# A change to a kernel

A Trainium2 kernel in raw Bass. Each change is traced through the code before it is run; then its result is given, and at the end why.

## The inputs

The reference program's inputs, by name, type and shape:

~~~text
x: float32 [8, 256, 128]
ctx_1024: float32 [8, 64, 128]
L0_attn_W_Q: float32 [16, 64, 128]
L0_attn_W_K: float32 [16, 64, 128]
L0_attn_W_V: float32 [16, 64, 128]
L0_attn_W_O: float32 [16, 128, 64]
L0_xattn_Wq: float32 [128, 128]
L0_xattn_bq: float32 [128]
L0_xattn_Wk: float32 [128, 128]
L0_xattn_bk: float32 [128]
L0_xattn_Wv: float32 [128, 128]
L0_xattn_bv: float32 [128]
L0_xattn_Wo: float32 [128, 128]
L0_xattn_bo: float32 [128]
L0_ffn_router_w: float32 [128, 14]
L0_ffn_rms_w: float32 [14, 128]
L0_ffn_w1: float32 [14, 128, 256]
L0_ffn_w2: float32 [14, 256, 128]
L0_ffn_rms_w_s: float32 [2, 128]
L0_ffn_w1_s: float32 [2, 128, 256]
L0_ffn_w2_s: float32 [2, 256, 128]
L1_attn_W_q: float32 [512, 128]
L1_attn_W_k: float32 [512, 128]
L1_attn_W_v: float32 [128, 128]
L1_attn_W_alpha_w: float32 [512, 128]
L1_attn_W_alpha_b: float32 [512]
L1_attn_W_o: float32 [128, 128]
L1_xattn_Wq: float32 [128, 128]
L1_ffn_router_w: float32 [64, 128]
L1_ffn_e_bias: float32 [64]
L1_ffn_Wg: float32 [64, 128, 64]
L1_ffn_Wu: float32 [64, 128, 64]
L1_ffn_Wd: float32 [64, 64, 128]
L1_ffn_SWg: float32 [128, 128]
L1_ffn_SWu: float32 [128, 128]
L1_ffn_SWd: float32 [128, 128]
~~~

## The kernel

This version passes the check below. Parts that the changes do not touch are left out, as marked.

~~~python
import math
from contextlib import ExitStack
import numpy as np
import concourse.bass as bass
from concourse import mybir
from concourse.alu_op_type import AluOpType as ALU
ACT = mybir.ActivationFunctionType
AX = mybir.AxisListType
F32 = mybir.dt.float32
F32R = mybir.dt.float32r
I32 = mybir.dt.int32
U32 = mybir.dt.uint32
ds = bass.ds
B, S, D = 8, 256, 128
N = B * S
T = N // 128
# ... lines 17 to 23 left out
H1 = 8
# ... lines 25 to 30 left out
LN_EPS, RMS_EPS, EPS = 1e-5, 1.1920929e-07, 1e-8
BIG = 1e30
def decoder_program(nc, a, out):
    CTX_PE = {"ck_ready": 1, "cv_ready": 2, "kn_ready": 3, "gt_ready": 4, "g2_ready": 5, "ke_ready": 6, "ve_ready": 7, "kk_ready": 8}
    CTX_ACT = {"ck_exp": 1, "wq_hi": 2, "g2_done": 10, "ke_done": 11, "ve_done": 12, "kk_done": 13}
# ... lines 36 to 81 left out
    def sem(name):
        name = COUNTS_ON[name][0] if name in COUNTS_ON else name
        if name not in sems:
            sems[name] = ctx.enter_context(nc.semaphore(name))
        return sems[name]
    def on(name, n):
        return COUNTS_ON[name][1] + n
    def sb(name, shape, dt=F32, scope=ctx):
        return scope.enter_context(nc.sbuf_tensor(name, shape, dt))
    with ctx:
        PS = ctx.enter_context(nc.psum_tensor("PS", [128, 8 * CH], F32))
        def bank(n, w=CH, k=1):
            return PS[:, n * CH:n * CH + (k - 1) * CH + w]
        Xp = sb("Xp", [128, (B + 1) * S])
        X = Xp[:, S:].rearrange("p (t d) -> p t d", d=D)
        XTh = sb("XTh", [128, N], F32R)
        XTl = sb("XTl", [128, N], F32R)
        ident = sb("ident", [128, 128])
# ... lines 100 to 104 left out
        st = sb("st", [128, T, 6])
        mv = sb("mv", [128, T, 2])
        rs = sb("rs", [128, T])
        nm = sb("nm", [128, T])
        nb = sb("nb", [128, T])
# ... lines 110 to 124 left out
        wdh = sb("wdh", [128, 3 * CH + 128], F32R)
        wdl = sb("wdl", [128, 3 * CH + 128], F32R)
        abias = sb("abias", [1, CH])
        abr = sb("abr", [128, CH], F32R)
        onesr = sb("onesr", [128, 128], F32R)
# ... lines 130 to 233 left out
        sd = ExitStack()
        VP = sb("VP", [128, N], F32, sd)
        AB = [sb(f"AB{q}", [32, 2, S], F32, sd) for q in range(2)]
        mb = sb("mb", [32, S + 1], F32, sd)
        db = sb("db", [32, S + 1], F32, sd)
        EE = sb("EE", [32, 2, S], F32, sd)
        rd = sb("rd", [32, S], F32, sd)
        wu = [sb(f"wu{q}", [32, 2, S], F32, sd) for q in range(2)]
# ... lines 242 to 248 stand in the diff
        LNP = sb("LNP", [128, 2, 128], F32, sd)
        VS = sb("VS", [128, S], F32, sd)
        R = H1 * S
        sd1 = ExitStack()
        QS = sb("QS", [128, 2, CH], F32, sd1)
        PRZ = sb("PRZ", [128, 2, 2, CH], F32, sd1)
        ZA = sb("ZA", [128, 2, CH], F32, sd1)
# ... lines 256 to 258 left out
        gb = [sb(f"gb{k}", [128, R], F32, sd) for k in range(2)]
        rb = [sb(f"rb{k}", [128, R], F32, sd) for k in range(2)]
        Wb = [sb(f"Wb{k}", [128, R], F32, sd) for k in range(2)]
        r0b = [sb(f"r0b{k}", [128, R], F32, sd) for k in range(2)]
        dfb = [sb(f"dfb{k}", [128, R], F32, sd) for k in range(2)]
        sd.close()
# ... lines 265 to 313 left out
        decay = nc.dram_tensor("decay", (B * H1, S), F32, kind="Internal").ap()
# ... lines 315 to 331 left out
        def bias(n, w):
# ... lines 333 to 344 left out
        def ln_stats(dve, n, c, src=None):
            for t in tiles(c):
                dve.bn_stats(st[:, t, :], src(t) if src else X[:, t, :]).then_inc(sem("ln_st"), 1)
            for t in tiles(c):
                dve.wait_ge(sem("ln_st"), T * n + t + 1)
                last = dve.bn_aggr(mv[:, t, :], st[:, t, :])
# ... lines 351 to 356 left out
        def ln_factors(pool, n, c):
            cc, k = slice(2 * c, 2 * c + 2) if n == 2 else slice(4 * c, 4 * c + 4), turn(n, c)
            pool.wait_ge(sem("ln_mv"), k + 1)
            pool.tensor_tensor(rs[:, cc], ms[:, cc], neghalf[:, cc], ALU.pow).then_inc(sem("ln_factor"), 1)
            pool.wait_ge(sem("ln_factor"), 2 * k + 1)
            pool.tensor_tensor(nb[:, cc], nm[:, cc], rs[:, cc], ALU.mult).then_inc(sem("ln_factor"), 1)
        def ln_norm(act, n, c, src=None):
            act.wait_ge(sem("ln_factor"), 2 * turn(n, c) + 2)
            for t in tiles(c):
                act.activation(X[:, t, :], src(t) if src else X[:, t, :], ACT.Identity, scale=rs[:, t:t + 1],
                               bias=nb[:, t:t + 1]).then_inc(sem("ln_x"), 1)
        def ln_transpose(pe, n, c, src=None, ready=None):
            for t in tiles(c):
                pe.wait_ge(sem(ready or "ln_x"), t + 1 if ready else T * n + t + 1)
                last = pe.transpose(ln_bank(n, c)[:, t % 4 * 128:t % 4 * 128 + 128], (src or X)[:, t, :], ident[:, :])
# ... lines 372 to 374 left out
        def ln_hi(act, n, c):
            act.wait_ge(sem("ln_T"), turn(n, c) + 1)
            act.activation(XTh[:, c * CH:c * CH + CH], ln_bank(n, c), ACT.Copy).then_inc(sem("ln_hi"), 1)
        def ln_lo(dve, n, c):
# ... lines 379 to 386 stand in the diff
        def half(x, h):
            return x[:, h * HALF:h * HALF + HALF]
        def later(x, h):
# ... lines 390 to 403 left out
        def _(sp):
# ... lines 405 to 413 left out
            sp.dma_start(X, a["x"]).then_inc(sem("x_in"), 16)
            sp.dma_start(wr_in[:, :], a["wr0"]).then_inc(sem("wr_in"), 16)
            for name, dst in (("wd", wd_in), ("abias", abias), ("wo1", wo1), ("wqe", wqe), ("wr1", wr1_in),
                              ("ebias", ebias), ("wsh", wsh)):
                sp.dma_start(dst[tuple([slice(None)] * len(dst.shape))], a[name]).then_inc(sem("l1_in"), 16)
# ... lines 419 to 462 left out
            for g in range(1, B):
# ... lines 464 to 467 left out
                sp.dma_start(Wb[g % 2][:, :].rearrange("p (h t) -> p h t", h=H1),
                             by_batch[g:g + 1, :, :].to_broadcast([128, H1, S])).then_inc(sem(f"decay_in{g % 2}"), 16)
# ... lines 470 to 501 left out
                sp.wait_ge(sem("ln_x"), 5 * T + 4 * c + 4)
# ... lines 503 to 505 left out
        def _(pool):
            pool.memset(ident[:, :], 0.0).then_inc(sem("zeroed"), 1)
# ... lines 508 to 542 left out
            def split_rest(i, m, raw, w):
                pool.wait_ge(sem("w_rounded"), i * SPLITS + m + 1)
                pool.tensor_tensor(WS[m % 2][:, w:2 * w], raw, WS[m % 2][:, 0:w].bitcast(F32), ALU.subtract).then_inc(sem("split_done"), 1)
# ... lines 546 to 582 left out
            pool.affine_select(out=below[:, :], in_=below[:, :], compare_op=ALU.is_ge, fill=0.0,
# ... lines 584 to 588 left out
            for c in range(NC_):
                cc = slice(4 * c, 4 * c + 4)
                ln_factors(pool, 1, c)
                pool.tensor_tensor(ms[:, cc], mv[:, cc, 1], rs[:, cc], ALU.mult).then_inc(sem("rms"), 1)
                pool.wait_ge(sem("rms"), 4 * c + 1)
                pool.tensor_tensor(ms[:, cc], ms[:, cc], rs[:, cc], ALU.mult).then_inc(sem("rms"), 1)
# ... lines 595 to 614 left out
            for b in range(1, B):
                rows_back(b)
                if b == 2:
                    pool.memset(mb[:, 0:1], -BIG).then_inc(sem("d_init"), 1)
# ... lines 619 to 625 stand in the diff
                if g in (5, 7):
                    ln_factors(pool, 3, (g - 5) // 2)
                d, f, r0 = dfb[g % 2], gb[g % 2], r0b[g % 2]
                for h in range(2):
# ... lines 630 to 667 left out
            def shared_rest(c):
# ... lines 669 to 671 left out
                pool.tensor_tensor(FHL[:, c % 2, :], FH[:, c % 2, :], FHH[:, c % 2, :].bitcast(F32), ALU.subtract).then_inc(sem("sh_hl"), 1)
# ... lines 673 to 692 left out
            for h, tt in enumerate(halves):
                pool.wait_ge(sem("f_hi"), h + 1)
                pool.tensor_tensor(GI1[:, tt, 64:128], FM[:, tt, :], GI1[:, tt, 0:64].bitcast(F32), ALU.subtract).then_inc(sem("gates_split"), 1)
# ... lines 696 to 698 left out
        def _(act):
            def fold_high(n):
                act.wait_ge(sem("fold"), n + 1)
                dst = (NVh if n < 4 else Mh)[:, n % 4 * CH:n % 4 * CH + CH]
                act.activation(dst, fold_bank(n), ACT.Copy, scale=1.0 if n < 4 else -1.0 / math.sqrt(DH)).then_inc(sem("fold_hi"), 1)
# ... lines 704 to 706 left out
            act.activation(ce[:, :, :], ck[:, :, :], ACT.Exp).then_inc(sem("ctx_act"), 1)
            act.activation(wqh[:, :], wx[:, 3, :], ACT.Copy).then_inc(sem("ctx_act"), 1)
            for n in range(4, 8):
                fold_high(n)
            def split_x(b, slot):
                act.activation(xh[slot][:, :], xall[:, ds(b * S, S)] if not isinstance(b, int) else xall[:, b * S:b * S + S],
                               ACT.Copy).then_inc(sem("xh_done"), 1)
# ... lines 714 to 718 left out
            for b in range(B):
                src = bank(2 + b % 2)[:, b // 2 * 128:b // 2 * 128 + 128]
                act.activation(G2[:, b, :], src, ACT.Copy, scale=kn[:, b:b + 1]).then_inc(sem("ctx_act"), 1)
            def exps(g, k):
                par, slot = (k - 1) % 2, (k - 1) % 4
                for q in range(4):
                    c, w = piece(q)
                    act.wait_ge(sem("masked"), g * 4 + q + 1)
                    last = act.activation(P[:, slot, c:c + w], P[:, slot, c:c + w], ACT.Exp, scale=-1.0,
                                          bias=mn[:, par, q:q + 1], accum_out=ls[:, par, q:q + 1])
                last.then_inc(sem("exp_done"), 1)
            with act.Fori(0, B // 2) as i:
                for k in range(STEPS):
                    g = i * STEPS + k
                    act.wait_ge(sem("u_ready"), g + 1)
                    act.activation(Uh[:, :], UB, ACT.Copy).then_inc(sem("u_hi"), 1)
# ... lines 735 to 737 left out
                    act.activation(VO[:, t, 4 * q4:4 * q4 + 4, :], UB, ACT.Copy).then_inc(sem("vo_done"), 1)
# ... lines 739 to 741 left out
            in_turn(lambda c: ln_norm(act, 0, c), lambda c: ln_hi(act, 0, c), 1)
            for c in range(NC_):
                act.wait_ge(sem("q_pe"), c + 1)
                act.activation(EQ[:, c * CH:c * CH + CH], bank(4 + c), ACT.Exp, bias=bq[:, 0:1]).then_inc(sem("q_act"), 1)
            for c in range(NC_):
                act.wait_ge(sem("q_pe"), NC_ + c + 1)
                act.activation(RQ[:, c * CH:c * CH + CH], bank(c), ACT.Ln, scale=float(DX)).then_inc(sem("q_act"), 1)
            for c in range(NC_):
                act.wait_ge(sem("q_act"), NC_ + c + 1)
                act.activation(RQ[:, c * CH:c * CH + CH], RQ[:, c * CH:c * CH + CH], ACT.Exp, scale=-0.5).then_inc(sem("q_act"), 1)
            def norm_and_scale(c):
                ln_norm(act, 1, c)
                act.wait_ge(sem("rms"), 4 * c + 4)
                for t in tiles(c):
                    act.wait_ge(sem("ln_x"), T + t + 1)
                    act.activation(XS[:, t, :], X[:, t, :], ACT.Copy, scale=rs2[:, t:t + 1]).then_inc(sem("xs_done"), 1)
            def scaled_T(c):
                act.wait_ge(sem("ln_T"), NC_ + c + 1)
                act.activation(XTs[:, c * CH:c * CH + CH], bank(c), ACT.Copy).then_inc(sem("ln_hi"), 1)
# ... lines 761 to 775 left out
            def slot_out(j):
# ... lines 777 to 779 left out
                act.activation(Y[j % RING][:, :], slot_y, ACT.Copy, scale=gslot[:, j:j + 1]).then_inc(sem("yt_done"), 1)
            for i in range(NT + 3):
                if i < NC_:
                    act.wait_ge(sem("down_done"), 16)
                    act.activation(OT[:, i * CH:i * CH + CH], bank(i), ACT.Copy).then_inc(sem("sums_out"), 1)
# ... lines 785 to 790 left out
            act.wait_ge(sem("ctx_pe"), CTX_PE["ke_ready"])
            act.activation(kTe[:, :], bank(4), ACT.Copy).then_inc(sem("ctx_act"), 1)
            act.wait_ge(sem("ctx_pe"), CTX_PE["ve_ready"])
# ... lines 794 to 800 stand in the diff
                               ACT.Copy).then_inc(sem("dsel_done"), 1)
# ... lines 802 to 817 stand in the diff
                act.activation(ZA[:, p, :], bank(6 + p), ACT.Abs).then_inc(sem("z_abs"), 1)
# ... lines 819 to 824 stand in the diff
                act.wait_ge(sem("z_prod"), 8 * q + 8)
                act.activation(LNP[:, q, :], PROD[:, q, :, :, :, :].rearrange("p r s b h -> p (r s b h)"), ACT.Ln).then_inc(sem("z_ln"), 1)
            def decay_in(q, src):
                act.wait_ge(sem("ab_T"), q + 1)
                act.activation(AB[q][:, :, :], src[0:32, :].rearrange("p (n t) -> p n t", n=2), ACT.Copy).then_inc(sem("ab_in"), 1)
# ... lines 830 to 832 left out
            def decay_high(q):
                act.wait_ge(sem("wu_ready"), q + 1)
                act.activation(WUr[q][0:32, :, :], wu[q][:, :, :], ACT.Copy).then_inc(sem("wu_hi"), 1)
            def first_weights(h):
                act.wait_ge(sem("w_bc"), h + 1)
                act.activation(half(Wb[0], h), FW, ACT.Copy).then_inc(sem("w0_out"), 1)
            pair_norm(0)
# ... lines 840 to 863 stand in the diff
                act.activation(X[:, 2 * b:2 * b + 2, :], y_bank(b).rearrange("p (t d) -> p t d", t=2), ACT.Copy).then_inc(sem("y_out"), 1)
            log_products(1)
            act.wait_ge(sem("signed_done"), 2)
            for g in range(B):
# ... lines 868 to 873 left out
                for h in range(2):
                    act.wait_ge(sem("scan1_done"), 2 * g + h + 1)
                    act.activation(later(gb[g % 2], h), later(r0b[g % 2], h), ACT.Sign, bias=tiny[:, 0:1]).then_inc(sem("sgn_done"), 1)
# ... lines 877 to 883 left out
                if g == 0:
                    decay_in(1, bank(3))
# ... lines 886 to 890 left out
            for c in range(NC_):
                act.wait_ge(sem("ln_T"), turn(3, c) + 1)
                act.activation(XTf[:, c * CH:c * CH + CH], bank(c), ACT.Copy).then_inc(sem("ln_hi"), 1)
# ... lines 894 to 896 left out
            for c in range(NC_):
                act.wait_ge(sem("e_pe"), c + 1)
                act.activation(PE_T[:, c * CH:c * CH + CH], bank(c)[0:64, :], ACT.Copy).then_inc(sem("e_act"), 1)
            in_turn(lambda c: ln_norm(act, 4, c), lambda c: ln_hi(act, 4, c), 1)
            for c in range(NC_):
                act.wait_ge(sem("router_T"), c + 1)
                act.activation(FL[:, c * CH:c * CH + CH], bank(4 + c)[0:64, :], ACT.Copy).then_inc(sem("router_out"), 1)
                if c % 2:
                    h = c // 2
                    act.wait_ge(sem("logits_T"), NC_ + h + 1)
                    act.activation(SCo[:, 8 * h:8 * h + 8, :], bank(4 + h).rearrange("p (t e) -> p t e", e=E1), ACT.Exp,
                                   scale=-1.0).then_inc(sem("f_exp"), 1)
            for c in range(NC_):
# ... lines 910 to 913 left out
                for k in EARLY[c]:
# ... lines 915 to 919 left out
                    act.activation(U4[:, k % 4, :], bank(5), ACT.Copy).then_inc(sem("ft_done"), 1)
# ... lines 921 to 923 left out
                act.activation(FHH[:, c % 2, :], FH[:, c % 2, :], ACT.Copy).then_inc(sem("sh_hh"), 1)
            for h in range(2):
                act.wait_ge(sem("f_step"), F_STEPS - 1 + h)
                act.activation(GI1[:, 8 * h:8 * h + 8, 0:64], FM[:, 8 * h:8 * h + 8, :], ACT.Copy).then_inc(sem("f_hi"), 1)
            for c in range(NC_):
                act.wait_ge(sem("gates_T"), c + 1)
                act.activation(SELT1[:, c * CH:c * CH + CH], bank(4 + c), ACT.Copy).then_inc(sem("gates_out"), 1)
            for c in range(NC_):
                act.wait_ge(sem("gates_T"), NC_ + c + 1)
                act.activation(FL[:, c * CH:c * CH + CH], bank(4 + c % 3)[0:64, :], ACT.Copy).then_inc(sem("coef_T"), 1)
            def round_f(U, k):
                act.wait_ge(sem("fh_done"), U + 1)
                act.activation(FHH[:, (k - 1) % 4, :], FH[:, (k - 1) % 4, :], ACT.Copy).then_inc(sem("fhh_done"), 1)
# ... lines 937 to 948 left out
            for c in range(NC_):
                act.activation(OT1[:, c * CH:c * CH + CH], bank(c), ACT.Copy).then_inc(sem("sums_out"), 1)
# ... lines 951 to 953 left out
        def _(dve):
            dve.wait_ge(sem("consts"), 7)
            dve.memset(sel2[:, 64:72].bitcast(F32), 0.0)
            dve.tensor_tensor(sel2[:, 0:64], ident[:, 0:64], ident[:, 64:128], ALU.add).then_inc(sem("sel2_done"), 1)
            dve.tensor_reduce(halfones[:, :], ident[:, :].rearrange("p (a c) -> p a c", a=2), AX.X, ALU.add).then_inc(sem("halves"), 1)
            by_head = lambda n: bank(n).rearrange("p (a d) -> p a d", a=4)
            def fold_rest(n):
# ... lines 961 to 963 left out
                dve.scalar_tensor_tensor(lo[:, cols], fold_bank(n), 1.0 if n < 4 else -1.0 / math.sqrt(DH),
                                         hi[:, cols].bitcast(F32), ALU.mult, ALU.subtract).then_inc(sem("fold_lo"), 1)
# ... lines 966 to 968 left out
            dve.tensor_tensor(ck[:, :, :], by_head(0), bias(0, 4), ALU.add).then_inc(sem("ctx_dve"), 1)
            dve.wait_ge(sem("ctx_act"), CTX_ACT["ck_exp"])
# ... lines 971 to 974 left out
            dve.tensor_tensor(cv[:, :, :], by_head(1), bias(1, 4), ALU.add).then_inc(sem("ctx_dve"), 1)
# ... lines 976 to 991 left out
            dve.wait_ge(sem("ctx_act"), CTX_ACT["wq_hi"])
# ... lines 993 to 998 left out
            dve.wait_ge(sem("ctx_act"), CTX_ACT["g2_done"])
            dve.memset(bank(2, CH, 2), 0.0).then_inc(sem("s_ready"), 1)
            dve.wait_ge(sem("x_in"), 16)
            def mask_and_max(g, k):
# ... lines 1003 to 1005 left out
                for q in range(4):
                    c, w = piece(q)
                    dve.tensor_tensor_reduce(out=P[:, slot, c:c + w], in0=scores(par, q), in1=cmask[:, 256 - w:256],
                                             scale=1.0, scalar=3e38, op0=ALU.add, op1=ALU.min,
# ... lines 1010 to 1167 left out
            def gates_step(n):
# ... lines 1169 to 1187 left out
                elif n == 6:
                    after_last()
                    done(dve.tensor_reduce(lm[:, :], Lg[:, :, :], AX.X, ALU.add))
# ... lines 1191 to 1199 left out
                else:
# ... lines 1201 to 1206 left out
                    else:
                        done(dve.tensor_reduce(gAB[:, s, :], eqE[:, :, :], AX.X, ALU.add))
# ... lines 1209 to 1237 left out
            dve.tensor_tensor(sel32[:, :], ident[0:64, 0:32], ident[0:64, 32:64], ALU.add).then_inc(sem("sel32_done"), 1)
            def pair_stats(b):
                if b:
                    dve.wait_ge(sem("y_sum"), b)
                else:
                    x = X[:, 0:2, :]
                    dve.wait_ge(sem("ya_in0"), on("ya_in0", 64))
                    dve.tensor_tensor(x, x, GA[:, 0:2, :], ALU.add).then_inc(sem("first_sum"), 1)
                    dve.wait_ge(sem("first_sum"), 1)
# ... lines 1247 to 1253 stand in the diff
                last.then_inc(sem("ln_ag"), 1)
                ln_shift(dve, turn(2, b), slice(2 * b, 2 * b + 2))
# ... lines 1256 to 1277 stand in the diff
                dve.wait_ge(sem("d_init"), 2)
                dve.tensor_tensor_scan(mb[:, 1:], av, bv, -BIG, ALU.add, ALU.max).then_inc(sem("r_step"), 1)
                dve.wait_ge(sem("r_step"), 5 * q + 1)
                dve.tensor_tensor(EE[:, 0, :], av, mb[:, 0:S], ALU.add).then_inc(sem("r_step"), 1)
                dve.tensor_tensor(EE[:, 1, :], bv, mb[:, 1:], ALU.subtract)
                dve.wait_ge(sem("r_step"), 5 * q + 2)
                dve.tensor_tensor(EE[:, 0, :], EE[:, 0, :], mb[:, 1:], ALU.subtract).then_inc(sem("ea_arg"), 1)
            def decay_weights(q):
                dve.wait_ge(sem("e_ab"), q + 1)
                dve.tensor_tensor_scan(db[:, 1:], EE[:, 0, :], EE[:, 1, :], 0.0, ALU.mult, ALU.add).then_inc(sem("r_step"), 1)
                dve.wait_ge(sem("r_step"), 5 * q + 3)
                dve.reciprocal(rd[:, :], db[:, 1:]).then_inc(sem("r_step"), 1)
                dve.tensor_tensor(EE[:, 0, :], EE[:, 0, :], db[:, 0:S], ALU.mult).then_inc(sem("r_step"), 1)
                dve.wait_ge(sem("r_step"), 5 * q + 5)
                dve.tensor_tensor(wu[q][:, :, :], EE[:, :, :], rd[:, :].rearrange("p (o t) -> p o t", o=1).to_broadcast([32, 2, S]),
                                  ALU.mult).then_inc(sem("wu_ready"), 1)
            def decay_low(q):
                dve.wait_ge(sem("wu_hi"), q + 1)
                dve.tensor_tensor(WUr[q][32:64, :, :], wu[q][:, :, :], WUr[q][0:32, :, :].bitcast(F32), ALU.subtract).then_inc(sem("wu_done"), 1)
            pair_stats(0)
# ... lines 1298 to 1323 stand in the diff
                    v = VP[:, g * S:g * S + S].rearrange("p (o t) -> p o t", o=1).to_broadcast([128, 4, S])
                    q = state_input(h).rearrange("p (h t) -> p h t", h=4)
                    dve.tensor_tensor(q, q, v, ALU.mult).then_inc(sem("qr_done"), 1)
            def first_scan(g):
# ... lines 1328 to 1330 left out
                if g:
                    dve.wait_ge(sem(f"decay_in{g % 2}"), (g + 1) // 2 * 16)
# ... lines 1333 to 1349 left out
            def state_stats(b):
                dve.wait_ge(sem("y_out"), b + 1)
                for t in (2 * b, 2 * b + 1):
                    dve.bn_stats(st[:, t, :], X[:, t, :]).then_inc(sem("ln_st"), 1)
                for t in (2 * b, 2 * b + 1):
                    dve.wait_ge(sem("ln_st"), 3 * T + t + 1)
                    last = dve.bn_aggr(mv[:, t, :], st[:, t, :])
                if b % 2:
                    last.then_inc(sem("ln_ag"), 1)
                    ln_shift(dve, turn(3, b // 2), slice(2 * b - 2, 2 * b + 2))
# ... lines 1360 to 1365 stand in the diff
                    state_stats(g - 3)
                for h in range(2):
                    state_diff(g, h)
                    if g:
                        floor_scan(g - 1, h)
                if g == 1:
                    decay_weights(1)
                if g == 2:
                    decay_low(1)
# ... lines 1375 to 1378 left out
            def masked_scores(h):
# ... lines 1380 to 1382 left out
                dve.tensor_tensor(sev[:, :, 0, :], sc_[:, :, 0, :], cmask[:, 128:192].rearrange("p (o s) -> p o s", o=1)
                                  .to_broadcast([128, B // 2, SC]), ALU.subtract).then_inc(sem("es_step"), 1)
                dve.tensor_copy(sev[:, :, 1, :], sc_[:, :, 1, :]).then_inc(sem("es_step"), 1)
            def row_reduce(h, after, op):
                tt = slice(8 * h, 8 * h + 8)
                dve.wait_ge(sem("es_step"), after)
                dve.tensor_reduce(em[:, tt], SE[:, tt, :], AX.X, op).then_inc(sem("es_step"), 1)
            def less_maximum(h, after):
                tt = slice(8 * h, 8 * h + 8)
                dve.wait_ge(sem("es_step"), after)
                dve.tensor_tensor(SE[:, tt, :], SE[:, tt, :], em[:, tt].rearrange("p (t o) -> p t o", o=1).to_broadcast([128, 8, SC]),
                                  ALU.subtract).then_inc(sem("es_step"), 1)
# ... lines 1395 to 1411 left out
            for c in range(NC_):
                ln_lo(dve, 4, c)
# ... lines 1414 to 1474 left out
            def rest_f(U, k):
                dve.wait_ge(sem("fhh_done"), U + 1)
                dve.tensor_tensor(FHL[:, (k - 1) % 4, :], FH[:, (k - 1) % 4, :], FHH[:, (k - 1) % 4, :].bitcast(F32),
                                  ALU.subtract).then_inc(sem("fhl_done"), 1)
# ... lines 1479 to 1503 left out
        def _(pe):
            def mm3(dst, l, r, start=True, stop=True, skip=False):
                pe.matmul(dst, l[0], r[0], start=start, stop=False, skip_group_check=skip)
                pe.matmul(dst, l[0], r[1], start=False, stop=False, skip_group_check=skip)
                return pe.matmul(dst, l[1], r[0], start=False, stop=stop, skip_group_check=skip)
# ... lines 1509 to 1523 left out
            for n in range(2):
                for p in range(4):
                    dst = bank(n)[:, p * 128:p * 128 + 128]
# ... lines 1527 to 1604 left out
                pe.wait_ge(sem("ln_lo"), c + 1)
# ... lines 1606 to 1611 left out
            for c in range(NC_):
                pe.wait_ge(sem("q_done"), c + 1)
                for t in tiles(c):
                    dst = bank(4 + c)[:, t % 4 * 128:t % 4 * 128 + 128]
# ... lines 1616 to 1618 left out
                pe.wait_ge(sem("ln_hi"), NC_ + c + 1)
# ... lines 1620 to 1666 left out
            def gather_T(j):
# ... lines 1668 to 1672 left out
                pe.transpose(slot_xT, XG[j % RING][:, :], ident[:, :]).then_inc(sem("xt_ready"), 1)
# ... lines 1674 to 1680 left out
            def hidden_T(j):
# ... lines 1682 to 1684 left out
                pe.transpose(slot_hT[:, 0:128], hS[j % 2][:, 0:128], ident[:, :])
                pe.transpose(slot_hT[:, 128:256], hS[j % 2][:, 128:256], ident[:, :]).then_inc(sem("ht_ready"), 1)
# ... lines 1687 to 1702 left out
            for i in range(NT + 3):
# ... lines 1704 to 1713 left out
                if 2 <= i < 2 + NC_:
                    pe.wait_ge(sem("sums_out"), i - 1)
                    for t in tiles(i - 2):
                        last = pe.transpose(bank(i - 2)[:, t % 4 * 128:t % 4 * 128 + 128], OT[:, t * 128:t * 128 + 128], ident[:, :])
# ... lines 1718 to 1727 left out
            last.then_inc(sem("ctx_pe"), 1)
            pe.wait_ge(sem("ctx_act"), CTX_ACT["ke_done"])
            pe.wait_ge(sem("hs_done"), on("hs_done", NT))
            pe.matmul(bank(5), wqe[:, 1, :], kTe[:, :], start=True, stop=True).then_inc(sem("ctx_pe"), 1)
# ... lines 1732 to 1794 stand in the diff
                if g in (0, 4):
                    pe.wait_ge(sem("wu_done"), g // 4 + 1)
                if g:
# ... lines 1798 to 1812 left out
            def states_product(g):
# ... lines 1814 to 1816 left out
                for r in range(2):
                    y = y_bank(g)[:, r * 128:r * 128 + 128]
                    pe.matmul(y, ident[:, :], X[:, 2 * g + r, :], start=r == 0, stop=False, skip_group_check=True)
                    for h in range(H1):
# ... lines 1821 to 1823 left out
            def floors_product(g):
                pe.wait_ge(sem("scan2_done"), 2 * g + 2)
                for r in range(2):
                    y = y_bank(g)[:, r * 128:r * 128 + 128]
                    for h in range(H1):
# ... lines 1829 to 1847 stand in the diff
                    weights_out(g - 1, 0)
                    states_product(g - 1)
                if g + 1 < B:
# ... lines 1851 to 1865 left out
            def context_scores(c):
                pe.wait_ge(sem("ln_hi"), turn(3, c) + 1)
# ... lines 1868 to 1873 left out
            for t in range(T):
                pe.wait_ge(sem("e_prob"), t // 8 + 1)
                last = pe.transpose(bank(t // 4)[0:64, t % 4 * 128:t % 4 * 128 + 128], SE[:, t, :], ident[:, :])
# ... lines 1877 to 1884 left out
            def router_logits(c):
                cc = slice(c * CH, c * CH + CH)
                pe.wait_ge(sem("ln_lo"), NC_ + B + c + 1)
                mm3(bank(4 + c), (wr1h[:, :], wr1l[:, :]), (XTh[:, cc], XTl[:, cc])).then_inc(sem("router_T"), 1)
            def logits_by_token(h):
                pe.wait_ge(sem("router_out"), 2 * h + 2)
                for t in range(8 * h, 8 * h + 8):
                    last = pe.transpose(bank(4 + h)[:, t % 8 * E1:t % 8 * E1 + E1], FL[:, t * 128:t * 128 + 128], ident[0:64, 0:64])
# ... lines 1893 to 1899 left out
            def shared_down(c):
                pe.wait_ge(sem("sh_hl"), on("sh_hl", c + 1))
                mm3(bank(c), (wshh[:, 256:384], wshl[:, 256:384]), (FHH[:, c % 2, :], FHL[:, c % 2, :]),
                    start=False, skip=True).then_inc(sem("sh_down"), 1)
            def gate_product(k):
                s, c = k // 4 % 4, k % 4
                return (W3h[s][:, 0:128], W3l[s][:, 0:128]), (XTh[:, c * CH:c * CH + CH], XTl[:, c * CH:c * CH + CH])
            def up_product(k):
                s, c = k // 4 % 4, k % 4
                return (W3h[s][:, 128:256], W3l[s][:, 128:256]), (XTh[:, c * CH:c * CH + CH], XTl[:, c * CH:c * CH + CH])
            def early_unit(k):
# ... lines 1911 to 1914 left out
                mm3(bank(4), *gate_product(k)).then_inc(sem("g_ready"), 1)
                pe.wait_ge(sem("ft_done"), k + 2)
                mm3(bank(5), *up_product(k)).then_inc(sem("fu_ready"), 1)
            for c in range(NC_):
# ... lines 1919 to 1921 left out
                mm3(bank(6), (wshh[:, 0:128], wshl[:, 0:128]), (XTh[:, cc], XTl[:, cc])).then_inc(sem("sh_g"), 1)
                if c:
                    pe.wait_ge(sem("sh_h"), on("sh_h", c))
                mm3(bank(7), (wshh[:, 128:256], wshl[:, 128:256]), (XTh[:, cc], XTl[:, cc])).then_inc(sem("sh_u"), 1)
# ... lines 1926 to 2022 left out
~~~

## The check

Each version is built for the chip and then run in the instruction-level simulator with its race detector on. The run must end, and the outputs must be finite and agree with the reference within bounds. A version can fail by a data race, a semaphore race, a deadlock, NaN or inf, wrong values, a read of memory that it has not written, or a refusal by the build. The simulator fills memory that was never written with NaN and refuses most reads of bytes that still belong to an earlier tile.

## Change 1, to the kernel above

~~~diff
--- before.py
+++ after.py
@@ -242,7 +242,6 @@
         WUr = [sb(f"WUr{q}", [64, 2, S], F32R, sd) for q in range(2)]
         dsel = [sb(f"dsel{k}", [64, H1, 128], F32R, sd) for k in range(4)]
         sel32 = sb("sel32", [64, 32], F32, sd)
-        nident = sb("nident", [128, 128], F32, sd)
         kTe = sb("kTe", [128, B * SC], F32, sd)
         ABs = sb("ABs", [128, 2, 2, 2, 4, H1], F32, sd)
         PROD = sb("PROD", [128, 2, 2, 2, 4, H1], F32, sd)
@@ -379,8 +378,11 @@
             dve.wait_ge(sem("ln_hi"), turn(n, c) + 1)
             dve.tensor_tensor(XTl[:, c * CH:c * CH + CH], ln_bank(n, c), XTh[:, c * CH:c * CH + CH].bitcast(F32),
                               ALU.subtract).then_inc(sem("ln_lo"), 1)
-        def pair_bank(b, t=None):
-            return bank(b % 2, S) if t is None else bank(b % 2)[:, t % 2 * 128:t % 2 * 128 + 128]
+        def part(x, t):
+            return x[:, t % 2 * 128:t % 2 * 128 + 128]
+        def sum2(b):
+            return bank(b % 2, S)
+        XT2, QB = bank(5, S), bank(4)
         def pair(b):
             return range(2 * b, 2 * b + 2)
         HALF = H1 // 2 * S
@@ -619,7 +621,7 @@
                     pool.memset(db[:, 0:1], 0.0).then_inc(sem("d_init"), 1)
                 ln_factors(pool, 2, b - 1)
             ln_factors(pool, 2, B - 1)
-            pool.wait_ge(sem("z_prod"), T)
+            pool.wait_ge(sem("b_sum"), T)
             for k in range(2):
                 pool.memset(gb[k][:, :].rearrange("p (h t) -> p h t", h=H1)[:, :, 0:1], 0.0).then_inc(sem("signed_done"), 1)
             for g in range(B):
@@ -794,7 +796,6 @@
             act.activation(vE[:, :, :], bank(6, CH, 2)[0:64, :].rearrange("p (b d) -> p b d", b=B), ACT.Copy).then_inc(sem("ctx_act"), 1)
             act.wait_ge(sem("ctx_pe"), CTX_PE["kk_ready"])
             act.activation(KK[:, :], bank(5), ACT.Copy, scale=1.0 / math.sqrt(D)).then_inc(sem("ctx_act"), 1)
-            act.activation(nident[:, :], ident[:, :], ACT.Copy, scale=-1.0).then_inc(sem("dsel_done"), 1)
             act.wait_ge(sem("sel32_done"), 1)
             for b in range(4):
                 act.activation(dsel[b][:, :, :], sel32[:, 8 * b:8 * b + 8].rearrange("p (h o) -> p h o", o=1).to_broadcast([64, H1, 128]),
@@ -802,16 +803,12 @@
             def pair_norm(b):
                 act.wait_ge(sem("ln_factor"), 2 * turn(2, b) + 2)
                 for t in pair(b):
-                    act.activation(X[:, t, :], pair_bank(b, t) if b else X[:, t, :], ACT.Identity, scale=rs[:, t:t + 1], bias=nb[:, t:t + 1]).then_inc(sem("ln_x"), 1)
+                    act.activation(X[:, t, :], part(sum2(b), t) if b else X[:, t, :], ACT.Identity, scale=rs[:, t:t + 1], bias=nb[:, t:t + 1]).then_inc(sem("ln_x"), 1)
             def pair_hi(b):
                 act.wait_ge(sem("ln_T"), turn(2, b) + 1)
-                act.activation(XTh[:, b * S:b * S + S], pair_bank(b), ACT.Copy).then_inc(sem("ln_hi"), 1)
+                act.activation(XTh[:, b * S:b * S + S], XT2, ACT.Copy).then_inc(sem("ln_hi"), 1)
             def query_and_decay(t):
                 p = t % 2
-                act.wait_ge(sem("dq_ready"), t + 1)
-                if t >= 2:
-                    act.wait_ge(sem("pr_done"), t - 1)
-                act.activation(QS[:, p, :], bank(4 + p), ACT.Copy, scale=1.0 / math.sqrt(64)).then_inc(sem("qs_done"), 1)
                 act.wait_ge(sem("dz_ready"), t + 1)
                 if t >= 2:
                     act.wait_ge(sem("z_prod"), t - 1)
@@ -819,6 +816,8 @@
                 if t >= 2:
                     act.wait_ge(sem("b_sum"), t - 1)
                 act.activation(PRZ[:, p, 1, :], bank(6 + p), ACT.Relu).then_inc(sem("z_pos"), 1)
+                act.wait_ge(sem("dq_ready"), t + 1)
+                act.activation(QS[:, p, :], QB, ACT.Copy, scale=1.0 / math.sqrt(64)).then_inc(sem("qs_done"), 1)
                 act.wait_ge(sem("z_abs"), t + 1)
                 act.activation(ZA[:, p, :], ZA[:, p, :], ACT.Sigmoid).then_inc(sem("z_sig"), 1)
             def log_products(q):
@@ -840,24 +839,26 @@
             pair_hi(0)
             query_and_decay(0)
             pair_norm(1)
+            pair_hi(1)
             query_and_decay(1)
-            pair_hi(1)
+            pair_norm(2)
             for b in range(1, B):
                 query_and_decay(2 * b)
+                if b + 1 < B:
+                    pair_hi(b + 1)
+                if b == 4:
+                    log_products(0)
                 if b == 5:
+                    decay_in(0, bank(0))
+                if b == 6:
                     decay_exp(0)
+                if b == 7:
+                    first_weights(0)
+                query_and_decay(2 * b + 1)
+                if b + 2 < B:
+                    pair_norm(b + 2)
                 if b == 6:
                     decay_high(0)
-                if b + 1 < B:
-                    pair_norm(b + 1)
-                    if b == 4:
-                        log_products(0)
-                    pair_hi(b + 1)
-                else:
-                    first_weights(0)
-                if b == 4:
-                    decay_in(0, bank(0))
-                query_and_decay(2 * b + 1)
             first_weights(1)
             def state_out(b):
                 act.wait_ge(sem("y1_done"), b + 1)
@@ -1247,7 +1248,7 @@
                     dve.tensor_tensor(x, x, GB[:, 0:2, :], ALU.add).then_inc(sem("first_sum"), 1)
                     dve.wait_ge(sem("first_sum"), 2)
                 for t in pair(b):
-                    dve.bn_stats(st[:, t, :], pair_bank(b, t) if b else X[:, t, :]).then_inc(sem("ln_st"), 1)
+                    dve.bn_stats(st[:, t, :], part(sum2(b), t) if b else X[:, t, :]).then_inc(sem("ln_st"), 1)
                 for t in pair(b):
                     dve.wait_ge(sem("ln_st"), T * 2 + t + 1)
                     last = dve.bn_aggr(mv[:, t, :], st[:, t, :])
@@ -1256,22 +1257,30 @@
             def pair_lo(b):
                 bb = slice(b * S, b * S + S)
                 dve.wait_ge(sem("ln_hi"), turn(2, b) + 1)
-                dve.tensor_tensor(XTl[:, bb], pair_bank(b), XTh[:, bb].bitcast(F32), ALU.subtract).then_inc(sem("ln_lo"), 1)
+                dve.tensor_tensor(XTl[:, bb], XT2, XTh[:, bb].bitcast(F32), ALU.subtract).then_inc(sem("ln_lo"), 1)
             def signed_values(b):
                 dve.wait_ge(sem("dv_ready"), b + 1)
-                dve.tensor_scalar(VS[:, :], pair_bank(b), 0.0, 2 * EPS, ALU.is_ge, ALU.mult).then_inc(sem("vp_done"), 1)
+                dve.tensor_scalar(VS[:, :], XT2, 0.0, 2 * EPS, ALU.is_ge, ALU.mult).then_inc(sem("vp_done"), 1)
                 dve.wait_ge(sem("vp_done"), 2 * b + 1)
-                dve.scalar_tensor_tensor(VP[:, b * S:b * S + S], pair_bank(b), EPS, VS[:, :], ALU.subtract, ALU.add).then_inc(sem("vp_done"), 1)
+                dve.scalar_tensor_tensor(VP[:, b * S:b * S + S], XT2, EPS, VS[:, :], ALU.subtract, ALU.add).then_inc(sem("vp_done"), 1)
             def products_and_sums(t):
                 p = t % 2
+                dve.wait_ge(sem("z_sig"), t + 1)
+                dve.tensor_reduce(PROD[:, t // 8, t % 2, :, t % 8 // 2, :], ZA[:, p, :].rearrange("p (h s d) -> p s h d", h=H1, s=2), AX.X, ALU.mult).then_inc(sem("z_prod"), 1)
                 dve.wait_ge(sem("qs_done"), t + 1)
                 dve.wait_ge(sem("dk_ready"), t + 1)
                 dve.tensor_tensor(PRZ[:, p, 0, :], bank(2 + p), QS[:, p, :], ALU.mult).then_inc(sem("pr_done"), 1)
                 dve.wait_ge(sem("z_pos"), t + 1)
                 dve.wait_ge(sem("pr_done"), t + 1)
                 dve.tensor_reduce(ABs[:, t // 8, t % 2, :, t % 8 // 2, :], PRZ[:, p, :, :].rearrange("p n (h d) -> p n h d", h=H1), AX.X, ALU.add).then_inc(sem("b_sum"), 1)
-                dve.wait_ge(sem("z_sig"), t + 1)
-                dve.tensor_reduce(PROD[:, t // 8, t % 2, :, t % 8 // 2, :], ZA[:, p, :].rearrange("p (h s d) -> p s h d", h=H1, s=2), AX.X, ALU.mult).then_inc(sem("z_prod"), 1)
+            def log_decays(q):
+                logs = LNP[:, q, :].rearrange("p (r s m) -> p r s m", r=2, s=2)
+                relu = ABs[:, q, :, 1, :, :].rearrange("p r b h -> p r (b h)")
+                dve.wait_ge(sem("z_ln"), q + 1)
+                dve.wait_ge(sem("b_sum"), 8 * q + 8)
+                dve.tensor_tensor(logs[:, :, 0, :], logs[:, :, 0, :], logs[:, :, 1, :], ALU.add).then_inc(sem("log_sum"), 1)
+                dve.wait_ge(sem("log_sum"), 2 * q + 1)
+                dve.tensor_tensor(relu, logs[:, :, 0, :], relu, ALU.subtract).then_inc(sem("log_sum"), 1)
             def decay_levels(q):
                 av, bv = AB[q][:, 0, :], AB[q][:, 1, :]
                 dve.wait_ge(sem("ab_in"), q + 1)
@@ -1298,26 +1307,28 @@
             pair_lo(0)
             products_and_sums(0)
             pair_stats(1)
-            products_and_sums(1)
-            pair_lo(1)
             signed_values(0)
             pair_stats(2)
+            pair_lo(1)
+            products_and_sums(1)
             signed_values(1)
             for b in range(1, B):
+                if b == 7:
+                    decay_low(0)
                 products_and_sums(2 * b)
                 if b + 1 < B:
                     pair_lo(b + 1)
-                if b == 6:
-                    decay_low(0)
-                products_and_sums(2 * b + 1)
                 if b + 2 < B:
                     pair_stats(b + 2)
+                if b == 4:
+                    log_decays(0)
+                if b == 6:
+                    decay_weights(0)
+                products_and_sums(2 * b + 1)
+                if b == 5:
+                    decay_levels(0)
                 if b + 1 < B:
                     signed_values(b + 1)
-                if b == 4:
-                    decay_levels(0)
-                if b == 5:
-                    decay_weights(0)
             def state_scan(g):
                 for h in range(2):
                     dve.wait_ge(sem("u_bc"), 2 * g + h + 1)
@@ -1360,6 +1371,8 @@
             for g in range(B):
                 state_scan(g)
                 first_scan(g)
+                if g == 0:
+                    log_decays(1)
                 if g == 1:
                     decay_levels(1)
                 if g >= 3:
@@ -1732,63 +1745,56 @@
             def pair_sum(b):
                 pe.wait_ge(sem(f"ya_in{b % 4}"), on(f"ya_in{b % 4}", b // 4 * 64 + 64))
                 pe.wait_ge(sem("shared_added"), on("shared_added", NC_))
-                if b >= 2:
-                    pe.wait_ge(sem("vp_done"), 2 * b - 2)
+                if b >= 3:
+                    pe.wait_ge(sem("ln_x"), T * 2 + 2 * b - 2)
                 for n, y in enumerate((X, GA, GB)):
-                    last = pe.matmul(pair_bank(b), ident[:, :], y[:, 2 * b:2 * b + 2, :].rearrange("p t d -> p (t d)"), start=n == 0, stop=n == 2)
+                    last = pe.matmul(sum2(b), ident[:, :], y[:, 2 * b:2 * b + 2, :].rearrange("p t d -> p (t d)"), start=n == 0, stop=n == 2)
                 last.then_inc(sem("y_sum"), 1)
             def pair_T(b):
+                if b:
+                    pe.wait_ge(sem("vp_done"), 2 * b)
                 pe.wait_ge(sem("ln_x"), T * 2 + 2 * b + 2)
                 for t in pair(b):
-                    last = pe.transpose(pair_bank(b, t), X[:, t, :], ident[:, :])
+                    last = pe.transpose(part(XT2, t), X[:, t, :], ident[:, :])
                 last.then_inc(sem("ln_T"), 1)
             def values(b):
                 bb, w = slice(b * S, b * S + S), slice(3 * CH, 3 * CH + 128)
                 pe.wait_ge(sem("ln_lo"), NC_ + b + 1)
-                mm3(pair_bank(b), (wdh[:, w], wdl[:, w]), (XTh[:, bb], XTl[:, bb])).then_inc(sem("dv_ready"), 1)
+                mm3(XT2, (wdh[:, w], wdl[:, w]), (XTh[:, bb], XTl[:, bb])).then_inc(sem("dv_ready"), 1)
             def token_products(t):
                 p, tok_cols = t % 2, slice(t * 128, t * 128 + 128)
-                for n, b0, what, free in ((0, 4, "dq_ready", "qs_done"), (1, 2, "dk_ready", "pr_done"), (2, 6, "dz_ready", "z_pos")):
-                    if t >= 2:
-                        pe.wait_ge(sem(free), t - 1)
+                for n, dst, what, free, lag in ((2, bank(6 + p), "dz_ready", "z_pos", 2), (0, QB, "dq_ready", "qs_done", 1), (1, bank(2 + p), "dk_ready", "pr_done", 2)):
+                    if t >= lag:
+                        pe.wait_ge(sem(free), t - lag + 1)
                     w = slice(n * CH, n * CH + CH)
                     if n == 2:
-                        pe.matmul(bank(b0 + p), onesr[:, :], abr[:, :], start=True, stop=False)
-                    mm3(bank(b0 + p), (XTh[:, tok_cols], XTl[:, tok_cols]), (wdh[:, w], wdl[:, w]), start=n < 2).then_inc(sem(what), 1)
+                        pe.matmul(dst, onesr[:, :], abr[:, :], start=True, stop=False)
+                    mm3(dst, (XTh[:, tok_cols], XTl[:, tok_cols]), (wdh[:, w], wdl[:, w]), start=n < 2).then_inc(sem(what), 1)
             def decays_T(q, dst):
-                pe.wait_ge(sem("z_ln"), q + 1)
-                pe.wait_ge(sem("b_sum"), 8 * q + 8)
-                sums = ABs[:, q, :, :, :, :].rearrange("p r n b h -> p r n (b h)")
-                logs = LNP[:, q, :].rearrange("p (r s m) -> p r s m", r=2, s=2)
+                pe.wait_ge(sem("log_sum"), 2 * q + 2)
                 for r in range(2):
-                    last = pe.matmul(dst[0:32, S + r * 128:S + r * 128 + 128], sums[:, r, 0, :], ident[:, :], start=True, stop=True)
-                    a_cols = dst[0:32, r * 128:r * 128 + 128]
-                    pe.matmul(a_cols, sums[:, r, 1, :], nident[:, :], start=True, stop=False)
-                    pe.matmul(a_cols, logs[:, r, 0, :], ident[:, :], start=False, stop=False)
-                    last = pe.matmul(a_cols, logs[:, r, 1, :], ident[:, :], start=False, stop=True)
+                    for n, c in ((0, S), (1, 0)):
+                        last = pe.transpose(dst[0:32, c + r * 128:c + r * 128 + 128], ABs[:, q, r, n, :, :].rearrange("p b h -> p (b h)"), ident[:, :])
                 last.then_inc(sem("ab_T"), 1)
+            pe.wait_ge(sem("ctx_act"), CTX_ACT["kk_done"])
             pair_T(0)
-            pe.wait_ge(sem("ctx_act"), CTX_ACT["kk_done"])
             pe.wait_ge(sem("ln_lo"), NC_ + 1)
             token_products(0)
             pair_sum(1)
-            token_products(1)
-            pair_T(1)
             values(0)
             pair_sum(2)
+            pair_T(1)
+            token_products(1)
             values(1)
             for b in range(1, B - 1):
                 token_products(2 * b)
+                if b + 2 < B:
+                    pair_sum(b + 2)
+                if b == 5:
+                    pe.wait_ge(sem("ln_x"), T * 2 + 14)
+                    decays_T(0, bank(0))
                 pair_T(b + 1)
-                if b == 4:
-                    pe.wait_ge(sem("dsel_done"), 1)
-                    pe.wait_ge(sem("vp_done"), 2 * b + 2)
-                    decays_T(0, bank(0))
                 token_products(2 * b + 1)
-                if b + 2 < B:
-                    if b == 4:
-                        pe.wait_ge(sem("ab_in"), 1)
-                    pair_sum(b + 2)
                 values(b + 1)
             token_products(T - 2)
             def inputs_out(g, h):
@@ -1829,19 +1835,22 @@
                         last = pe.matmul(y, rb[g % 2][:, h * S + r * 128:h * S + r * 128 + 128], wo1e[:, :],
                                          start=False, stop=h == H1 - 1, skip_group_check=True)
                 last.then_inc(sem("y1_done"), 1)
-            pe.wait_ge(sem("dsel_done"), 5)
+            pe.wait_ge(sem("dsel_done"), 4)
             pe.wait_ge(sem("wu_done"), 1)
-            pe.wait_ge(sem("vp_done"), 2 * B)
+            pe.wait_ge(sem("ln_x"), T * 3)
+            pe.wait_ge(sem("ab_in"), 1)
             weights_out(0, 0, first=True)
             token_products(T - 1)
             weights_out(0, 1, first=True)
+            pe.wait_ge(sem("vp_done"), 2 * B)
             pe.wait_ge(sem("qs_done"), T)
             inputs_out(0, 0)
             pe.wait_ge(sem("z_pos"), T)
             inputs_out(0, 1)
-            pe.wait_ge(sem("pr_done"), T)
-            decays_T(1, bank(3))
             for g in range(B):
+                if g == 1:
+                    pe.wait_ge(sem("pr_done"), T)
+                    decays_T(1, bank(3))
                 if g == 2:
                     pe.wait_ge(sem("ab_in"), 2)
                 if g:
~~~

### Trace

1. The hunks in order:
- `nident` goes.
- `pair_bank` becomes `part`, `sum2(b)` (banks 0/1), `XT2` (bank 5, 256 columns) and `QB` (bank 4).
- Pool waits `b_sum` >= T, formerly `z_prod` >= T.
- ACT loses the `nident` write and its `dsel_done` increment. `query_and_decay` now takes z first, then q from `QB`. The driver loop is reordered.
- DVE: `pair_lo` and `signed_values` read `XT2`. `products_and_sums` does `z_prod` first. `log_decays` is new, with semaphore `log_sum`. The loop is reordered.
- PE: `pair_sum`, `pair_T`, `token_products`, `decays_T` and the loop change. The `dsel_done` target becomes 4, and `decays_T(1, bank(3))` moves to g == 1.

2. Banks now: sums 0/1, dk 2/3, QB 4, XT2 5, dz 6/7. The earlier user of bank 5 is KK, read by ACT before `kk_ready`'s successor `kk_done`. PE waits `kk_done` before `pair_T(0)`. Bank 4 is read for kTe and bank 6 (two banks) for vE, both before KK on ACT. Since kk_done=13 is the last of the in-order ctx_act increments, all three reads have finished. Closed.

3. `dsel_done`: four dsel activations, one increment each, give 4, and PE waits 4. `nident` has no printed reader left in `decays_T`. Closed.

4. XT2 lifecycle. `pair_T(b)` writes after `vp_done` >= 2b, so `signed_values(b-1)` has finished both reads of XT2. ACT `pair_hi(b)` waits ln_T; DVE `pair_lo(b)` waits ln_hi; `values(b)` waits `ln_lo` NC_+b+1, so it overwrites after pair_lo's read, itself after pair_hi's. `signed_values` waits `dv_ready` b+1. The first trip has no vp wait, covered by kk_done. Closed.

5. Sum banks. `pair_sum(b)` for b >= 3 waits ln_x 2T+2b-2, meaning `pair_norm(b-2)` (tiles through 2b-3) has finished. bn_stats reads precede that norm through ln_mv and ln_factor. For b=1 and 2, bank 1 and bank 0 were last used by earlier stages. Formerly b=2 waited vp_done 2 for its own pair 0 in bank 0; now pair 0 uses XT2, and bank 0 prior use is the sums stage, as bank 1's was for b=1. `shared_added` NC_ closes it as far as printed.

6. QB, single buffered: `token_products(t)` for t >= 1 waits `qs_done` >= t, i.e. QS copy t-1. ACT's copy t waits dq_ready t+1. QS[p] is rewritten at t having dropped the `pr_done` t-1 wait. Is it still ordered? Before it in `query_and_decay(t)`, ACT waits `b_sum` >= t-1, which is sums of t-2. That DVE reduce waits pr_done t-1, the product that read QS[p]. Closed.

7. ZA and PRZ: ZA[p] Abs at t waits z_prod t-1. PRZ[p,1] Relu waits b_sum t-1. PRZ[p,0] is rewritten by DVE at t; its earlier reader is the `b_sum` reduce t-2 on DVE. No direct wait is printed, but z_pos t+1 is not before the product; qs_done t+1 is, and ACT's qs copy t follows its wait on b_sum t-1. Closed. dz bank free: z_pos t-1 implies Relu done, and Abs precedes on ACT; `z_abs` for t-2 was waited by ACT before Sigmoid, while z_pos comes after Abs in the same in-order queue. The same relation held before.

8. Does the z-first order deadlock? PE t: dz, dq, dk; dq needs qs_done t. ACT t: dz_ready, z_prod t-1, b_sum t-1, dq_ready, copy, sigmoid. DVE t: z_sig, z_prod, qs, dk, product, sum. All point backwards in t. Closed.

9. Run the prologue. PE: T0, tp0, sum1, values0, sum2, T1 (vp 2), tp1 (qs 1), values1. ACT: norm0, hi0, qd0, norm1, hi1, qd1, norm2. DVE: stats0, lo0, ps0, stats1, sv0, stats2, lo1, ps1, sv1.
 norm1 needs the Pool factors after stats1; T1 needs norm1 and sv0, which needs values0, issued before. hi1 needs T1; lo1 needs hi1. tp1 needs lo1? `token_products(1)` uses tile 1 of pair 0, already ready. tp1 comes after T1; qd1 comes after hi1. values1 waits lo1, which precedes ps1. No cycle.

10. Loop b=1. PE: tp2, sum3, T2, tp3, values2. ACT: qd2, hi2, qd3, norm3. DVE: ps2, lo2, stats3, ps3, sv2. tp2 reads pair 1's XTh/XTl: values1 waited ln_lo for pair 1. sum3 waits ln_x 2T+4, norm1, done. T2 waits vp 4, sv1, before ps2, and norm2. hi2 after qd2; lo2 after ps2. stats3 waits y_sum 3, issued before T2. ps3 needs tp3. values2 needs lo2. No cycle. Pool's `ln_factors(pool, 2, b-1)` sits behind `rows_back(b)`, which is left out and unchanged.

11. Middle, log path q=0. ACT b=4: qd8, hi5, `log_products(0)` waits z_prod 8, tiles 0..7: reached. DVE b=4: ps8, lo5, stats6, `log_decays(0)`, z_ln 1 and b_sum 8. PE b=5: tp10, sum7, ln_x 2T+14 (norm6), `decays_T(0)`, T6. ACT: norm6 is at the end of b=4, after qd9. norm6 needs stats6, which needs sum6, issued at PE b=4. Good. It writes bank 0, whose last data was pair 6's sum, read by norm6. Then ACT b=5: qd10, hi6, decay_in(0) waits ab_T 1, issued before T6. DVE b=5: ps10, lo6, stats7, ps11, decay_levels(0). decays_T's log_sum 2 was set in DVE b=4. No cycle.

12. Is `decays_T` order kept? Formerly a = log0+log1-relu; now `relu` slot n=1 is overwritten by (log0+log1)-relu, and n=1 goes to column 0, n=0 to column S. Same mapping: `sums[:, r, 0]` to S. Transposes take [128, 32] to [32,128], from ABs slice (b h) contiguous, fp32. Four transposes into bank 0: each region written once. The `relu` output is in place, identical elements, and log_sum 2q+1 orders the first sum. The second op's ABs read follows b_sum 8q+8. log_sum is on one engine with totals 2 per q; PE waits 2q+2. Closed.

13. Does another access use ABs[:,0] later? The b_sum reduces at t >= 8 write q=1. ABs for q=1 is completed at t=15; `log_decays(1)` is in DVE's g == 0. z_ln 2 comes from `log_products(1)`, printed before ACT's g loop and after all `state_out` definitions. Pool's gate on b_sum T rather than z_prod T: gb aliases QS/PRZ/ZA, perhaps. b_sum T follows all z_prod on DVE, and z_prod incremented in the same queue earlier. DVE completes in order; ABs' sum also had waited pr_done. ZA reads finished, PRZ reads finished. PROD/LNP live in `sd`; PROD's reader log_products(1) then runs without Pool waiting on it, as before.

14. ACT, b=6: qd12, hi7, decay_exp(0), qd13, then `decay_high(0)`. DVE b=6: ps12, lo7, `decay_weights(0)` needs e_ab 1, ps13, sv7. DVE `decay_levels(0)` ended b=5, and decay_exp follows qd12 on ACT, so e_ab follows. qd13 does not need weights. decay_high waits wu_ready. DVE b=7: `decay_low(0)` first, waits wu_hi 1, ACT's end of b=6. ps14 next. No cycle; qd13's z_prod 12 is satisfied by ps11.

15. End. ACT b=7: qd14, `first_weights(0)` waits w_bc 1, then qd15, first_weights(1). PE tail: tp14, then dsel 4, wu_done, ln_x 3T, ab_in 1, `weights_out(0,0)`, tp15, weights_out(0,1). ACT's norm7 is at b=5, ln_x 3T is reached. FW's bank is in omitted lines; formerly vp_done 2B and later ab_in were required, so FW plausibly covers banks 0/1, which norm7, norm6 and decay_in(0) free. Its two halves are 1024 columns, two banks. For half 1, w0_out ordering lies in omitted lines. wu_done 1 comes from decay_low(0) ahead of ps14. tp15 needs qs_done 15, from qd14, before first_weights(0). No cycle.

16. `inputs_out(0,0)` follows vp_done 16, qs_done 16, formerly qs_done alone: banks 4/5 are QB and XT2, now free of sv7 and the last q copy. inputs_out(0,1) waits z_pos 16; Abs precedes it on ACT.

17. `decays_T(1, bank(3))` at g=1 waits pr_done 16 and log_sum 4. DVE log_decays(1) in g=0 follows state_scan(0) and first_scan(0). ACT's g=0 ends with `decay_in(1, bank(3))`, waiting ab_T 2, while PE's g=1 starts with it. Would PE at g=0 need ACT past that line, or DVE g=0 after log_decays? PE g=0 work includes the next group's `inputs_out(1,·)` under `g + 1 < B`; its waits are in lines left out. ACT before decay_in does both Sign steps for g=0, needing scan1_done. DVE g=0's state_diff needs scan1_done too. ACT's decay_in needs log_decays(1) and PE g=1's start. PE's g=0 needs of ACT at g=0 precede decay_in unless the unseen lines after 886 matter; those come after. DVE `decay_levels(1)` at g=1 waits ab_in 2.

18. Bank 3 before decays_T(1): does any writer use banks 2/3 at g=0? y_bank is in omitted lines, and `states_product(g-1)` starts at g=1, after a g == 2 wait on ab_in 2. `weights_out(g-1, 0)` at g=1 follows decays_T. At g == 1, states_product(0) writes y_bank(0) whose bank is unseen. Formerly decays_T preceded with ab_in 2 waited only at g=2, so the g=1 bank differed from 3. Unchanged.

19. Memory: dropping nident frees 512 bytes. ABs, LNP belong to `sd`, while gb..dfb overlap `sd1` by scope; `sd` stays live until closed after them. Deferred reads of ABs[q=1], LNP into g=0 stay in `sd` space, not `sd1`. PROD also. Closed.

20. `log_decays` reads: SBUF two-input tensor_tensor, start partition 0 both. Legal. Transpose output to PSUM fp32, M=32. Legal. Same-bank two-engine access: XT2 in bank 5 alone; the sums in bank 0 versus decays_T closed in step 11. b=5 `pair_sum(7)` is bank 1. decay_in reads bank 0 until ab_in; weights_out waits it.

21. No fault stands. The riskiest new access is the overwrite of bank 0 by `decays_T(0)`, closed by `pe.wait_ge(sem("ln_x"), T * 2 + 14)`; next is the QS overwrite, closed by the `b_sum` wait before it. The forecast is a pass, with residual risk in the unprinted FW and w_bc lines.

Verdict before the run: it passes the check (chance of passing: 77 in 100).

### Result

The version passed the check. It also gave the right result on a Trainium2 chip.

## Why change 1 passed

A near version read memory that it had not written, or went out of bounds:

~~~text
RuntimeError: Attempt to read data for sbuf tensor QS (id: 169) accessed memory that's potentially conflicting with
  - gb0 (line 90, 
~~~

From that version to this one:

~~~diff
--- before.py
+++ after.py
@@ -622,5 +622,5 @@
                 ln_factors(pool, 2, b - 1)
             ln_factors(pool, 2, B - 1)
-            pool.wait_ge(sem("z_prod"), T)
+            pool.wait_ge(sem("b_sum"), T)
             for k in range(2):
                 pool.memset(gb[k][:, :].rearrange("p (h t) -> p h t", h=H1)[:, :, 0:1], 0.0).then_inc(sem("signed_done"), 1)
~~~

The risk is scratch memory reused under other names. `QS`, `PRZ` and `ZA` are allocated under `sd1`, and the near version's message shows that `gb0` occupies bytes of `QS`.

Pool zeroes the first column of each head in `gb` once its wait passes. In the old order of `products_and_sums`, the `z_prod` reduce came last, after the product reading `QS` and the `b_sum` reduce reading `PRZ`. `z_prod` >= T (16) therefore came after every scratch read.

The change moves the `z_prod` reduce first. At t = 15 it brings `z_prod` to 16 while DVE has yet to read `QS[:, 1, :]` in `dve.tensor_tensor(PRZ[:, p, 0, :], bank(2 + p), QS[:, p, :], ALU.mult)`. The near version keeps the old wait, so Pool writes `gb0` before that read, and the simulator refuses a read of `QS` that conflicts with `gb0`.

`pool.wait_ge(sem("b_sum"), T)` keeps it right: the 16th `b_sum` reduce itself waits `pr_done` 16 and `z_pos` 16, so the `QS` and `PRZ` reads are over. The `ZA` read precedes it on DVE, whose queue the Trainium skill's PSUM page calls strict FIFO. The deciding rule, wait on the last reader of reused bytes, comes from the code and the message. The near version on a chip: not run.

The trace in hindsight. Two side remarks are false, and neither touches the verdict. Step 16 says that `inputs_out(0,0)` formerly followed "qs_done alone", but the old code waited `vp_done` 2B earlier on PE, ahead of `weights_out(0, 0, first=True)`. Step 18 puts `states_product(g-1)` at g=1 "after a g == 2 wait on ab_in 2", but that wait is reached only one trip later, so it does not guard `states_product(0)`. Step 13 decided it, but only in part: it says "gb aliases QS/PRZ/ZA, perhaps" and that "b_sum T follows all z_prod on DVE", so the new wait is closed. It does not say that the old `z_prod` wait would now release Pool before the t = 15 read of `QS`. Step 21 named the bank 0 overwrite as riskiest instead; the near version's failure lies in the Pool wait.

Steps 15, 17 and 18 rest on left-out lines: `FW`'s bank and `w_bc`, the waits in `inputs_out`, and `y_bank`. The pass settles those doubts for the simulator's check; the chip's right result agrees without testing each ordering.

To carry over. When a change reorders the steps of a loop body, recheck each later wait that used the formerly last step's semaphore as a sign that scratch memory is free; it must follow the last read of every buffer whose bytes are reused.
